# A change to a kernel

A Trainium2 kernel in raw Bass for eight cores. Each change is traced through the code before it is run; then its result is given, and at the end why.

## The inputs

From the reference program:

~~~python
kernel_name = 'mk_adaln_d1_jaxref_1024_43c8be'
def setup_inputs(seed: int = 0):
    np.random.seed(seed)
    _w = jnp.asarray
    def _L0_attn_setup():
        import jax, jax.numpy as jnp
        import numpy as np
        D_MODEL, N_HEADS, N_KV, HEAD_DIM, D_LAT = (1024, 8, 2, 128, 32)
        N_REP = N_HEADS // N_KV
        B, T = (2, 2048)
        key = jax.random.key(seed)
        ks = jax.random.split(key, 8)
        s = lambda fan_in: 1.0 / np.sqrt(fan_in)
        return {'x': jax.random.normal(ks[0], (B, T, D_MODEL), jnp.float32), 'wq': jax.random.normal(ks[1], (D_MODEL, N_HEADS * HEAD_DIM), jnp.float32) * s(D_MODEL), 'wk_down': jax.random.normal(ks[2], (D_MODEL, N_KV * D_LAT), jnp.float32) * s(D_MODEL), 'wv_down': jax.random.normal(ks[3], (D_MODEL, N_KV * D_LAT), jnp.float32) * s(D_MODEL), 'wk_up': jax.random.normal(ks[4], (D_LAT, HEAD_DIM), jnp.float32) * s(D_LAT), 'wv_up': jax.random.normal(ks[5], (D_LAT, HEAD_DIM), jnp.float32) * s(D_LAT), 'wo': jax.random.normal(ks[6], (N_HEADS * HEAD_DIM, D_MODEL), jnp.float32) * s(N_HEADS * HEAD_DIM)}
    _L0_attn_in = _L0_attn_setup()
    def _L0_ffn_setup():
        import jax, jax.numpy as jnp
        import numpy as np
        TOP_K = 2
        key = jax.random.key(seed)
        ks = jax.random.split(key, 8)
        B, T, D, H, E = (2, 2048, 1024, 512, 8)
        s = 1.0 / np.sqrt(D)
        return {'x': jax.random.normal(ks[0], (B, T, D), dtype=jnp.float32), 'W_g': jax.random.normal(ks[1], (D, E), dtype=jnp.float32) * s, 'W_gate': jax.random.normal(ks[2], (E, D, H), dtype=jnp.float32) * s, 'W_up': jax.random.normal(ks[3], (E, D, H), dtype=jnp.float32) * s, 'W_down': jax.random.normal(ks[4], (E, H, D), dtype=jnp.float32) * (1.0 / np.sqrt(H)), 'W_shared_gate': jax.random.normal(ks[5], (D, H), dtype=jnp.float32) * s, 'W_shared_up': jax.random.normal(ks[6], (D, H), dtype=jnp.float32) * s, 'W_shared_down': jax.random.normal(ks[7], (H, D), dtype=jnp.float32) * (1.0 / np.sqrt(H))}
    _L0_ffn_in = _L0_ffn_setup()
    _L0_c = _w((lambda *s: np.random.randn(*s).astype(np.float32) * 0.05)(8, 1024))
    _L0_wmod = _w((lambda *s: np.random.randn(*s).astype(np.float32) * 0.05)(1024, 6 * 1024) * (1024 ** -0.5))
    _d = {
        "L0_attn_x": _L0_attn_in["x"],
        "L0_attn_wq": _L0_attn_in["wq"],
        "L0_attn_wk_down": _L0_attn_in["wk_down"],
        "L0_attn_wv_down": _L0_attn_in["wv_down"],
        "L0_attn_wk_up": _L0_attn_in["wk_up"],
        "L0_attn_wv_up": _L0_attn_in["wv_up"],
        "L0_attn_wo": _L0_attn_in["wo"],
        "L0_ffn_W_g": _L0_ffn_in["W_g"],
        "L0_ffn_W_gate": _L0_ffn_in["W_gate"],
        "L0_ffn_W_up": _L0_ffn_in["W_up"],
        "L0_ffn_W_down": _L0_ffn_in["W_down"],
        "L0_ffn_W_shared_gate": _L0_ffn_in["W_shared_gate"],
        "L0_ffn_W_shared_up": _L0_ffn_in["W_shared_up"],
        "L0_ffn_W_shared_down": _L0_ffn_in["W_shared_down"],
        "L0_c": _L0_c,
        "L0_wmod": _L0_wmod,
    }
    _x0 = _d["L0_attn_x"]
    _d["L0_attn_x"] = jax.random.normal(jax.random.fold_in(jax.random.key(seed), 1), (8, 2048, 1024), dtype=_x0.dtype)
    del _x0
    return _d
~~~

## The kernel

This version passes the check below. Parts that the changes do not touch are left out, as marked.

~~~python
import numpy as np
import ml_dtypes
from contextlib import ExitStack
import concourse.bass as bass
import concourse.mybir as mybir
from concourse.bass_utils import run_bass_kernel_spmd
F32 = mybir.dt.float32
BF16 = mybir.dt.bfloat16
AX = mybir.AxisListType.X
ALU = mybir.AluOpType
ACT = mybir.ActivationFunctionType
T = 2048
D = 1024
NQT = T // 128
NDC = D // 128
LAT = 32
E = 8
NE = E + 1
HE = 512
# ... lines 20 to 23 left out
NXR = 8
# ... lines 25 to 31 stand in the diff
def units_to(c):
    return sum(4 * (4 * b + 4) for b in range(c))
# ... lines 34 to 37 left out
def phys(e):
    return 0 if e == E else (e + 1) % 8
def prep_rows(c):
    s = [("st", i) for i in range(4 * c, 4 * c + 4)] + [("rs", c)]
    return s + [("n1", i) for i in range(4 * c, 4 * c + 4)]
# ... lines 43 to 49 left out
    return s
# ... lines 51 to 63 stand in the diff
    for n, u in enumerate(units):
# ... lines 65 to 69 left out
def weave(main, extra):
    s, k = [], 0
    for n, x in enumerate(main):
        s.append(x)
        is_open = x[0] == "pj" and x[3] < 3
        while k < len(extra) * (n + 1) // len(main) and not (is_open and extra[k][0] in ("mr", "wo")):
            s.append(extra[k])
            k += 1
    return s + extra[k:]
def with_weights(s, w):
    return spread(s, w) if w else s
def loads(pages, experts):
    return [("w", e, k) for k in pages for e in experts if not (e == E and k >= 16)]
def attention(c):
    s = []
    for u in range(units_to(c), units_to(c + 1)):
        s.append(("u", u))
        for back in (3,):
            v = u - back
            if v >= 0 and UNITS[v][2] == 4 * UNITS[v][0] + 3:
                s.append(("nz", UNITS[v][0], UNITS[v][1]))
    return s
def merge(units, pieces):
    heads = []
    for x in units:
        if x[0] == "u":
            heads.append([x])
        else:
            heads[-1].append(x)
    s, k = [], 0
    for n, h in enumerate(heads):
        s += h
        upto = len(pieces) * (n + 1) // len(heads)
# ... lines 103 to 136 stand in the diff
    s = [("ml", 0), ("ml", 1)] + [("lx", i) for i in range(8)] + [("ml", 2)] + [("lx", i) for i in range(8, 12)]
    s += [("ml", 3)] + [("lx", i) for i in range(12, 16)] + [("ml", 4), ("ml", 5)]
    s += [("ma", 0, 0), ("wup", 0)] + [("ma", 0, k) for k in range(1, 8)]
    for dc in range(NDC + 1):
# ... lines 141 to 146 left out
    rows = [[("mr", m, 0), ("mr", m, 1)] for m in range(6)]
# ... lines 148 to 210 stand in the diff
                for k in range(1, 4):
                    at[x[:3] + (k,)] = at[x]
    return at
def build_program():
# ... lines 215 to 221 left out
    dwo = nc.dram_tensor("wo", [D, D], F32, kind="ExternalInput")
    dwg = nc.dram_tensor("w_g", [D, E], F32, kind="ExternalInput")
    dwgate = nc.dram_tensor("w_gate", [E, D, HE], F32, kind="ExternalInput")
    dwup = nc.dram_tensor("w_up", [E, D, HE], F32, kind="ExternalInput")
    dwdown = nc.dram_tensor("w_down", [E, HE, D], F32, kind="ExternalInput")
    dwsg = nc.dram_tensor("w_sg", [D, HE], F32, kind="ExternalInput")
    dwsu = nc.dram_tensor("w_su", [D, HE], F32, kind="ExternalInput")
# ... lines 229 to 231 left out
    d_h2 = nc.dram_tensor("h2_rows", [T, D], BF16, kind="Internal")
    dy = nc.dram_tensor("y", [T + 128, D], F32, kind="ExternalOutput")
# ... lines 234 to 253 left out
    with ctx:
        def sb(name, shape, dt):
            return nc.alloc_sbuf_tensor(name, shape, dt)
        def sem(name):
            return ctx.enter_context(nc.semaphore(name))
        base, _top = nc.bump_sbuf(220800)
        def at(name, shape, dt, off):
            return nc.alloc_sbuf_tensor_at(name, shape, dt, offset=base + off)
        w_k = [at("w_%d" % k, [128, 8, 512], BF16, 8192 * k) for k in range(24)]
        def low(name, shape, dt, page, off=0):
            return at(name, shape, dt, 8192 * page + off)
        def high(name, shape, dt, page, off=0):
            return at(name, shape, dt, 8192 * page + 4096 + off)
        wm = low("wm", [128, 8, 2 * D], F32, 0)
        xr = low("xr", [128, NXR, 2 * D], F32, 8)
# ... lines 269 to 272 left out
        ones32 = high("ones32", [128, 128], F32, 3, 2048)
# ... lines 274 to 280 stand in the diff
        wkv_bf = high("wkv_bf", [128, NDC, 128], BF16, 9)
# ... lines 282 to 297 left out
        rfac = high("rfac", [128, 512], F32, 13, 2048)
# ... lines 299 to 305 stand in the diff
        wg_bf = high("wg_bf", [128, NDC, 8], BF16, 23, 2560)
# ... lines 307 to 314 stand in the diff
        r_v = high("r_v", [128, NT, E], F32, 23, 1536)
# ... lines 316 to 318 left out
        gbv = at("gbv", [128, D], BF16, 196608)
        identb = at("identb", [128, 128], BF16, 198656)
# ... lines 321 to 324 left out
        idx_g = at("idx_g", [128, NR], mybir.dt.int32, 199712)
        idx_s = at("idx_s", [128, 2, NR], mybir.dt.int32, 199168)
        w_slot = at("w_slot", [128, NR], F32, 200032)
        w_addr = at("w_addr", [128, NR], mybir.dt.int32, 200192)
        xg = at("xg", [128, 2, D], BF16, 200448)
# ... lines 330 to 333 left out
        yb = at("yb", [128, 2, D], F32, 212736)
# ... lines 335 to 349 left out
        r_pad = high("r_pad", [128, NR], F32, 8, 3008)
# ... lines 351 to 358 stand in the diff
        rr = at("rr", [128, 512], F32, 210688)
        sp = [ctx.enter_context(nc.psum_tensor("sp%d" % i, [128, 2, 512], F32)) for i in range(2)]
        ps = [sp[i // 2][:, i % 2, :] for i in range(4)]
        ps += [ctx.enter_context(nc.psum_tensor("ps%d" % i, [128, 512], F32))[:, :] for i in range(4, 8)]
        psb = [p.bitcast(BF16) for p in ps]
        d_const, d_id, d_c = sem("d_const"), sem("d_id"), sem("d_c")
        d_x = [sem("d_x%d" % k) for k in range(NXR)]
        d_mod = [sem("d_mod%d" % k) for k in range(8)]
        d_wup, d_kd, d_kv = sem("d_wup"), sem("d_kd"), sem("d_kv")
        d_wq = [sem("d_wq%d" % k) for k in range(8)]
# ... lines 369 to 379 stand in the diff
        d_wm = [sem("d_w_" + m) for m in ("gate", "up", "down")]
        d_sc = [sem("d_sc%d" % k) for k in range(2)]
        p_mod, p_wup = sem("p_mod"), sem("p_wup")
        p_wqt, p_wqm, p_wo, p_tr = sem("p_wqt"), sem("p_wqm"), sem("p_wo"), sem("p_tr")
# ... lines 384 to 389 stand in the diff
        v_macc, v_mod, v_wup, v_wo = sem("v_macc"), sem("v_mod"), sem("v_wup"), sem("v_wo")
        v_st, v_hT, v_proj = sem("v_st"), sem("v_hT"), sem("v_proj")
        v_k2, v_knm, v_q2, v_kvb = sem("v_k2"), sem("v_knm"), sem("v_q2"), sem("v_kvb")
# ... lines 393 to 402 stand in the diff
        SCHED = schedule()
        XB = banks(SCHED)
# ... lines 405 to 416 left out
        with nc.Block() as block:
            @block.sync
            def _(sync):
# ... lines 420 to 430 left out
                def load_wsd(n):
# ... lines 432 to 434 left out
                    if n >= 2:
                        sync.wait_ge(g_wsd, n - 1)
                    c, dch = n // 2, n % 2
                    sync.dma_start(out=wsd_in[n % 2][:], in_=dwsd[128 * c:128 * (c + 1), 512 * dch:512 * (dch + 1)]
                                   ).then_inc(d_wsd[n % 2], 16)
# ... lines 440 to 479 stand in the diff
# ... lines 480 to 482 left out
                    elif kind == "lws":
# ... lines 484 to 498 stand in the diff
            @block.gpsimd
            def _(gpsimd):
                gpsimd.dma_start(out=wk_in[:], in_=dwkd.ap().rearrange("(p k) n -> p k n", k=8)).then_inc(d_kd, 16)
                gpsimd.dma_start(out=wv_bf[:], in_=dwvd.ap().rearrange("(p k) n -> p k n", k=8)).then_inc(d_kv, 16)
                gpsimd.dma_start(out=wg_bf[:], in_=dwg.ap().rearrange("(p k) n -> p k n", k=8)).then_inc(d_kv, 16)
# ... lines 504 to 523 left out
                def normalise1(i):
# ... lines 525 to 527 left out
# ... lines 528 to 533 stand in the diff
# ... lines 534 to 536 left out
# ... lines 537 to 561 stand in the diff
                    elif k == 15:
# ... lines 563 to 580 stand in the diff
                    if e == E:
                        done = d_ws
                    elif e == 7:
                        done = d_w7
                    gpsimd.dma_start(out=w_k[k][:, phys(e), :], in_=src).then_inc(done, 16)
                def scale_wsd(n):
# ... lines 587 to 590 left out
                    cols = slice(512 * (n % 2), 512 * (n % 2 + 1))
                    gpsimd.tensor_tensor(w_k[16 + n][:, phys(E), :], wsd_in[n % 2][:], gbv[:, cols],
                                         ALU.mult).then_inc(g_wsd, 1)
                def weight_parts():
                    gpsimd.wait_ge(v_hot, 1)
                    for q in range(4):
                        hot = r_map[q][:, :, 2, :]
                        for k in range(3):
# ... lines 599 to 625 stand in the diff
                    kind, n = item[0], item[1]
# ... lines 627 to 638 left out
                    elif kind == "s_d":
# ... lines 640 to 646 stand in the diff
                freed = {}
                def claim(b):
                    if b in freed:
                        pe.wait_ge(*freed.pop(b))
                def wup():
# ... lines 652 to 756 left out
                def scores(u):
# ... lines 758 to 764 left out
                    for hh in range(2):
                        claim(2 * (u % 2) + hh)
# ... lines 767 to 773 stand in the diff
                        for hh in range(2):
                            t = pe.matmul(sp[u % 2][:, hh, 0:128], identb[:], masked[:], start=False, stop=True,
                                          skip_group_check=True)
                    t.then_inc(p_s, 1)
# ... lines 778 to 814 left out
                def router(i):
                    pe.wait_ge(v_xr, i + 1)
# ... lines 817 to 826 stand in the diff
                    cols = r_sx[:].rearrange("p a b -> p (a b)")
# ... lines 828 to 835 left out
                def slot_map():
# ... lines 837 to 844 left out
                    t.then_inc(p_map, 1)
# ... lines 846 to 865 stand in the diff
# ... lines 866 to 868 left out
                def load_place(t):
                    k = t % 2
                    if w_place[k] is not None:
# ... lines 872 to 890 stand in the diff
                        m = expert_mm(t, ps[0][:, :], xT[t % 2][:, dc, :], dc, dc == 0, dc == NDC - 1)
# ... lines 892 to 898 stand in the diff
                        m = expert_mm(t, ps[1][:, :], xT[t % 2][:, dc, :], 8 + dc, dc == 0, dc == NDC - 1)
                    m.then_inc(p_u, 1)
                    freed[1] = (v_act, t + 1)
                def act_transpose(t):
# ... lines 903 to 908 left out
                    freed[5] = (a_aT, t + 1)
# ... lines 910 to 917 stand in the diff
                        for hc in range(4):
                            m = expert_mm(t, ps[6 + dch][:, :], actT[:, t % 2, hc, :],
                                          16 + 2 * hc + dch, hc == 0, hc == 3)
                        m.then_inc(p_dn, 1)
                        freed[6 + dch] = (v_y, 2 * t + dch + 1)
                for item in SCHED:
# ... lines 924 to 952 left out
                    elif kind == "xr":
# ... lines 954 to 959 stand in the diff
# ... lines 960 to 971 left out
            def _(vec):
# ... lines 973 to 1030 left out
                    vec.tensor_tensor(wo_pk[:, grp, cols], ps[XB[("wo", grp, dch)]], gbv[:, cols], ALU.mult).then_inc(v_wo, 1)
# ... lines 1032 to 1046 left out
                    vec.tensor_scalar(hT_at(dc, 512 * c, 512), psb[XB[("tr", c, q)]][:, 512:1024], ca_col[:, dc:dc + 1],
                                      sa_col[:, dc:dc + 1], ALU.mult, ALU.add).then_inc(v_hT, 1)
# ... lines 1049 to 1104 left out
                def normalise(i):
# ... lines 1106 to 1117 left out
                    vec.wait_ge(v_ln, i + 1)
                    vec.wait_ge(g_rstd, i + 1)
                    vec.scalar_tensor_tensor(h2o[:, i % 2, :], lnt[:], st_mv[:, i, 1:2], sab[:], ALU.mult,
                                             ALU.add).then_inc(v_h2, 1)
                def router_copy(i):
# ... lines 1123 to 1131 stand in the diff
                def per_tile(v):
                    return v[:, :, None].to_broadcast([128, NT, E])
                def top_sub():
                    vec.wait_ge(v_lg, NT)
                    vec.wait_ge(v_h2, NT)
# ... lines 1137 to 1139 left out
                def top_two():
# ... lines 1141 to 1147 left out
                    for k, sel in enumerate((r_s1, r_s2)):
# ... lines 1149 to 1153 left out
                        if k == 0:
                            then(vec.scalar_tensor_tensor(r_p[:], sel[:], -2.0, r_p[:], ALU.mult, ALU.add))
# ... lines 1156 to 1163 stand in the diff
                    then(vec.tensor_tensor(rf, wf, r_hi[:, 0, :], ALU.subtract))
# ... lines 1165 to 1203 left out
                def slot_tables():
# ... lines 1205 to 1221 left out
                    then(vec.tensor_scalar(r_ex[:, 2, :], r_ex[:, 0, :], float(E - 1), 1.0, ALU.min, ALU.add))
# ... lines 1223 to 1228 stand in the diff
                    if t:
# ... lines 1230 to 1252 stand in the diff
                vec.memset(wq_aug[1][:], 0.0).then_inc(v_init, 1)
# ... lines 1254 to 1258 left out
                for item in SCHED:
# ... lines 1260 to 1298 left out
                    elif kind == "s_d":
# ... lines 1300 to 1305 stand in the diff
                        down(n)
            @block.scalar
            def _(act):
# ... lines 1309 to 1394 left out
                def x_copy(t):
                    act.wait_ge(p_xt, t + 1)
                    if t >= 2:
                        act.wait_ge(p_u, t - 1)
                    act.copy(xT[t % 2][:].rearrange("p a b -> p (a b)"), psb[4]).then_inc(a_xt, 1)
                def act_copy(t):
                    act.wait_ge(p_at, t + 1)
# ... lines 1402 to 1413 stand in the diff
# ... lines 1414 to 1425 left out
                    elif kind == "u":
# ... lines 1427 to 1432 stand in the diff
                        hot_rows()
# ... lines 1434 to 1447 left out
    shared = {
        "wq": f32(inputs["L0_attn_wq"]),
        "wk_down": f32(inputs["L0_attn_wk_down"]),
        "wv_down": f32(inputs["L0_attn_wv_down"]),
        "wk_up": f32(inputs["L0_attn_wk_up"]),
        "wv_up": f32(inputs["L0_attn_wv_up"]),
# ... lines 1454 to 1473 left out
~~~

## The check

Each version is built for the chip and then run in the instruction-level simulator with its race detector on. The run must end, and the outputs must be finite and agree with the reference within bounds. A version can fail by a data race, a semaphore race, a deadlock, NaN or inf, wrong values, a read of memory that it has not written, or a refusal by the build. The simulator fills memory that was never written with NaN and refuses most reads of bytes that still belong to an earlier tile.

## Change 1, to the kernel above

~~~diff
--- before.py
+++ after.py
@@ -25,7 +25,7 @@
 NT = T // 128
 NR = 39
 NV = 6
-NX = 4
+NX = 6
 UNITS = [(c, p, j) for c in range(4) for p in range(4) for j in range(4 * c + 4)]
 UNO = {u: n for n, u in enumerate(UNITS)}
 NU = len(UNITS)
@@ -51,13 +51,17 @@
 def post(i):
     ahead = [("ldx", i + 2)] if i + 2 < NT else []
     return [ahead + [("out", i, 0), ("out", i, 1)], [("stat", i)], [("n", i)], [("xr", i)], [("rt", i)]]
-def post_run(tiles):
+def shared(t):
+    return [[("sg", t)], [("su", t)], [("sa", t)], [("sd", t, 0), ("sd", t, 1)]]
+def steps(posts, shares):
     s = []
-    for step in range(2 * len(tiles) + 5):
-        for n, i in enumerate(tiles):
-            k = step - 2 * n
-            if 0 <= k < 5:
-                s += post(i)[k]
+    for step in range(2 * NT + 12):
+        for i in posts:
+            if 0 <= step - 2 * i < 5:
+                s += post(i)[step - 2 * i]
+        for t in shares:
+            if 0 <= step - 2 * t - 4 < 4:
+                s += shared(t)[step - 2 * t - 4]
     return s
 def spread(units, pieces):
     s, k = [], 0
@@ -103,34 +107,21 @@
         s += pieces[k:upto]
         k = upto
     return s
-SLOT = {t: t % 4 if t < 12 else t % 2 for t in range(NT)}
-EARLIER = {t: [b for b in range(t) if SLOT[b] == SLOT[t]] for t in range(NT)}
-USES = [sum(SLOT[t] == k for t in range(NT)) for k in range(4)]
-def shared_tile(t):
-    s = [("g", t)]
+USES = [sum(t % NX == k for t in range(NT)) for k in range(NX)]
+def routed_tile(t):
+    s = []
+    if t + 2 < NR:
+        s.append(("gat", t + 2))
+    s.append(("g", t))
     if t:
         s.append(("at", t - 1))
     s.append(("u2", t))
-    if t + 1 < NT:
+    if t + 1 < NR:
         s.append(("xt", t + 1))
     if t:
         s.append(("dn", t - 1))
-    if t + 3 < NT:
-        s.append(("lh", t + 3))
-    if 2 < t + 2 < 14:
-        s.append(("ly", t + 2))
-    if t in (13, 14):
-        s.append(("ly", t + 1))
     return s
-def routed_tile(t):
-    s = []
-    if t + 2 < NT + NR:
-        s.append(("gat", t + 2))
-    s += [("g", t), ("at", t - 1), ("u2", t)]
-    if t + 1 < NT + NR:
-        s.append(("xt", t + 1))
-    s.append(("dn", t - 1))
-    return s
+HELD = 10
 LOW = (8, 0, 1, 2)
 UPP = (3, 4, 5, 6)
 def schedule():
@@ -148,63 +139,44 @@
     fold = [("wo", g, d) for g in range(2) for d in range(2)]
     s += prep_rows(0) + prep_turn(0) + weave(prep_project(0), prep_rows(1))
     f = weave(prep_turn(1) + prep_project(1), sums[2] + rows[2] + fold)
-    f = with_weights(weave(f, prep_rows(2)), [("lwo", h) for h in range(8)] + loads((15, 16, 17), UPP) + loads((16, 17), LOW))
+    f = with_weights(weave(f, prep_rows(2)), [("lwo", h) for h in range(8)] + loads((15, 16), UPP) + loads((16, 17), LOW))
     s += merge(attention(0), f)
     f = weave(prep_turn(2) + prep_project(2), sums[3] + rows[3] + sums[4] + rows[4])
     f = with_weights(weave(f, prep_rows(3)), loads((18, 19), LOW) + loads((8, 9, 10, 11), LOW))
     s += merge(attention(1), f)
     f = weave(prep_turn(3) + prep_project(3), sums[5] + rows[5])
     f = with_weights(f, loads((12, 13, 14, 15), LOW) + loads((20, 21), LOW))
-    f += [("ldx", 0), ("ldx", 1)] + with_weights(post_run(range(0, 3)), loads((22, 23), LOW) + loads((6, 14), UPP))
-    s += merge(attention(2), f)
-    f = with_weights(post_run(range(3, 12)), loads(range(8), LOW) + loads((0,), UPP))
     w = [("lws", 0), ("lws", 1)]
     for n in range(8):
         w += [("wsd", n)] + ([("lws", n + 2)] if n < 6 else [])
-    f = weave(f, w) + loads((12, 13), UPP)
+    f += [("ldx", 0), ("ldx", 1)] + with_weights(weave(steps(range(0, 3), ()), w), loads(range(8), (E,)) + loads((22, 23), LOW))
+    s += merge(attention(2), f)
+    f = with_weights(steps(range(3, 12), range(0, HELD)), loads(range(8), LOW[1:])) + loads((12, 13), UPP)
     s += merge(attention(3), f)
     s += [("pv", NU - 2), ("pv", NU - 1), ("nz", 3, 3), ("tail", 0)]
-    s += [("lh", 0), ("lh", 1), ("lh", 2), ("ly", 0), ("ly", 1), ("ly", 2)]
-    rest = {n: [] for n in range(-1, NT)}
-    for n, i in enumerate(range(12, 16)):
-        for k in range(5):
-            rest[n - 1 + (k + 1) // 2 if k else n - 1] += post(i)[k]
-    s += rest[-1]
-    s.append(("xt", 0))
-    early = loads((20, 21, 22, 4, 5), UPP)
-    late = loads((7, 9, 10, 11, 18, 19, 8, 23, 1, 2, 3), UPP)
-    for t in range(NT):
-        s += shared_tile(t)
-        s += rest[t]
-        if t == 4:
-            s += [("s_a", 0), ("s_b", 0)] + early
-        if t == 5:
-            s += [("s_c", 0), ("s_d", 0)]
-        if t == 7:
-            s.append(("s_e", 0))
-        if t == 8:
-            s.append(("s_f", 0))
-        if t >= 8:
-            s += late[:7]
-            del late[:7]
-    s += [("gat", NT), ("gat", NT + 1), ("xt", NT)]
+    s += with_weights(steps(range(12, 16), (HELD, HELD + 1)), loads((1, 2, 3), UPP))
+    s += [("s_a", 0), ("s_b", 0)] + loads((22, 11, 5), UPP)
+    rest = [sum(shared(t), []) for t in range(HELD + 2, NT)]
+    s += rest[0] + [("s_c", 0), ("s_d", 0)] + loads((0, 6, 14), UPP)
+    s += rest[1] + rest[2] + loads((18, 4, 19), UPP) + rest[3] + [("s_e", 0), ("s_f", 0)]
+    s += loads((20, 17, 21, 7, 9, 10), UPP) + [("gat", 0), ("gat", 1), ("xt", 0)] + loads((8, 23), UPP)
     last = [("w", 7, k) for k in range(24)]
-    for t in range(NT, NT + NR):
+    for t in range(NR):
         s += routed_tile(t)
-        if t > NT:
+        if t:
             s += last[:2]
             del last[:2]
-    s += [("at", NT + NR - 1), ("dn", NT + NR - 1)]
+    s += [("at", NR - 1), ("dn", NR - 1)]
     return s
 def banks(sched):
-    rings = ((0, 1, 2, 3, 4, 5, 6, 7), (6, 7), (2, 3))
+    rings = ((0, 1, 2, 3, 4, 5, 6, 7), (6, 7), (0, 1, 4, 5, 6, 7))
     phase, n, at = 0, 0, {}
     for x in sched:
         if x[0] in ("u", "tail"):
             new = 1 if x[0] == "u" else 2
             if new != phase:
                 phase, n = new, 0
-        if x[0] in ("wup", "wqt", "wqf", "mc", "mr", "wo", "tr", "kn", "qn", "out", "xr", "rt") or (x[0] == "pj" and x[3] == 0):
+        if x[0] in ("wup", "wqt", "wqf", "mc", "mr", "wo", "tr", "kn", "qn", "out", "xr", "rt", "sg", "su", "sa", "sd") or (x[0] == "pj" and x[3] == 0):
             at[x] = rings[phase][n % len(rings[phase])]
             n += 1
             if x[0] == "pj":
@@ -274,7 +246,7 @@
         wupT = high("wupT", [128, 2, 32], BF16, 3, 2560)
         k2 = high("k2", [128, 512], BF16, 3, 2688)
         wq_aug = [high("wq_aug%d" % h, [128, 4, 4, 128], BF16, 4 + h) for h in range(2)]
-        xTr = [high("xTr%d" % k, [128, NDC, 128], BF16, 4, 2048 * k) for k in range(2)]
+        xTr = [high("xTr%d" % k, [128, NDC, 128], BF16, (4, 17, 0)[k // 2], 2048 * (k % 2)) for k in range(NX)]
         h2o = high("h2o", [128, 2, D], BF16, 5)
         acc = [high("acc%d" % m, [128, D], F32, pg) for m, pg in enumerate((6, 17, 6, 14, 6, 14))]
         z_sb = [high("z_sb%d" % k, [128, T], BF16, 7 + k) for k in range(2)]
@@ -299,7 +271,7 @@
         wk_in = high("wk_in", [128, NDC, 64], BF16, 16)
         wku_s = high("wku_s", [32, 2, 128], F32, 15)
         wo_in = high("wo_in", [128, 4, 4 * D], BF16, 18)
-        xw = [high("xw%d" % k, [128, D], F32, 18 + k) for k in range(NX)]
+        xw = [high("xw%d" % k, [128, D], F32, (18, 19, 20, 21, 6, 14)[k]) for k in range(NX)]
         ca1 = high("ca1", [128, D], F32, 22)
         sab = high("sab", [128, D], BF16, 23)
         lg = high("lg", [128, NT, E], F32, 23, 2048)
@@ -307,8 +279,9 @@
         st_bn = high("st_bn", [128, 2, 2, 6], F32, 23, 2688)
         st_mv = high("st_mv", [128, NT, 2], F32, 23, 2784)
         st_l = high("st_l", [128, NQT, 4], F32, 23, 3040)
-        r_map = [high("r_map%d" % k, [128, 8, NV, NR], BF16, pg) for k, pg in enumerate((7, 9, 10, 11))]
-        r_col = [high("r_col%d" % k, [128, NT, 128], BF16, 18 + k) for k in range(2)]
+        r_map = [at("r_map%d" % k, [128, 8, NV, NR], BF16, 200448 + 3744 * k) for k in range(3)]
+        r_map.append(high("r_map3", [128, 8, NV, NR], BF16, 7))
+        r_col = [high("r_col%d" % k, [128, NT, 128], BF16, 9 + k) for k in range(2)]
         r_p = high("r_p", [128, NT, E], F32, 23)
         r_s1 = high("r_s1", [128, NT, E], F32, 23, 512)
         r_s2 = high("r_s2", [128, NT, E], F32, 23, 1024)
@@ -351,8 +324,9 @@
         r_ex = high("r_ex", [128, 3, NR], F32, 8, 3168)
         nb = at("nb", [128, 4, D], BF16, 212736)
         pT = at("pT", [128, 4, 2, 512], BF16, 200448)
-        h_rows = [xg[:, 0, :], xg[:, 1, :]] + [high("h_rows%d" % k, [128, D], BF16, 1, 2048 * (k - 2))[:, :] for k in (2, 3)]
-        y_rows = [yb[:, 0, :], yb[:, 1, :]] + [high("y_rows%d" % k, [128, D], F32, k)[:, :] for k in (2, 3)]
+        th = [at("th%d" % k, [128, HE], F32, 212736 + 2048 * k) for k in range(2)]
+        act_h = [at("act_h%d" % k, [128, HE], BF16, 216832 + 1024 * k) for k in range(2)]
+        actT_h = [at("actT_h%d" % k, [128, 4, 128], BF16, 218880 + 1024 * k) for k in range(2)]
         nln = at("nln", [8, 512], F32, 208640)
         bbf = at("bbf", [8, 512], BF16, 210688)
         rl = at("rl", [128, 512], F32, 208640)
@@ -369,11 +343,8 @@
         d_wo = [sem("d_wo%d" % k) for k in range(2)]
         d_bound = [sem("d_bound%d" % k) for k in range(2)]
         d_xw = [sem("d_xw%d" % k) for k in range(NX)]
-        d_x1 = [sem("d_x1%d" % k) for k in range(NX)]
         d_h2w = [sem("d_h2w%d" % k) for k in range(2)]
-        d_hg = [sem("d_hg%d" % k) for k in range(4)]
-        d_yl = [sem("d_yl%d" % k) for k in range(4)]
-        d_y = [sem("d_y%d" % k) for k in range(4)]
+        d_y = [sem("d_y%d" % k) for k in range(NX)]
         d_xg = [sem("d_xg%d" % k) for k in range(2)]
         d_wsd = [sem("d_wsd%d" % k) for k in range(2)]
         d_ws, d_w7 = sem("d_ws"), sem("d_w7")
@@ -384,6 +355,7 @@
         p_proj, p_nrm = sem("p_proj"), sem("p_nrm")
         p_s, p_pv, p_out = sem("p_s"), sem("p_pv"), sem("p_out")
         p_xr, p_rt, p_rank, p_map = sem("p_xr"), sem("p_rt"), sem("p_rank"), sem("p_map")
+        p_sg, p_su, p_sa, p_sd = sem("p_sg"), sem("p_su"), sem("p_sa"), sem("p_sd")
         p_xt, p_g, p_u, p_at, p_dn = sem("p_xt"), sem("p_g"), sem("p_u"), sem("p_at"), sem("p_dn")
         v_self, v_init = sem("v_self"), sem("v_init")
         p_row, v_row = sem("p_row"), sem("v_row")
@@ -393,10 +365,12 @@
         v_z, v_x1, v_xr, v_h2 = sem("v_z"), sem("v_x1"), sem("v_xr"), sem("v_h2")
         v_mv, v_ln, v_lg = sem("v_mv"), sem("v_ln"), sem("v_lg")
         v_sub, v_top, v_hot, v_tab = sem("v_sub"), sem("v_top"), sem("v_hot"), sem("v_tab")
+        v_sg, v_su, v_sd = sem("v_sg"), sem("v_su"), sem("v_sd")
         v_act, v_y = sem("v_act"), sem("v_y")
         a_c, a_n1, a_hT = sem("a_c"), sem("a_n1"), sem("a_hT")
         a_wqT, a_wq, a_proj, a_bd = sem("a_wqT"), sem("a_wq"), sem("a_proj"), sem("a_bd")
         a_exp, a_ln, a_rd, a_rexp, a_silu = sem("a_exp"), sem("a_ln"), sem("a_rd"), sem("a_rexp"), sem("a_silu")
+        a_th, a_sT = sem("a_th"), sem("a_sT")
         a_xt, a_aT, a_hot = sem("a_xt"), sem("a_aT"), sem("a_hot")
         g_rs1, g_rstd, g_n1 = sem("g_rs1"), sem("g_rstd"), sem("g_n1")
         g_wsd, g_part = sem("g_wsd"), sem("g_part")
@@ -440,40 +414,17 @@
                 def load_x(i):
                     if i == 0:
                         sync.wait_ge(p_wo, 4)
+                    elif i == 4:
+                        sync.wait_ge(p_row, 8)
                     if i >= NX:
-                        sync.wait_ge(d_x1[i % NX], 16 * (i // NX))
-                        sync.wait_ge(v_ln, i - NX + 1)
+                        sync.wait_ge(d_y[i % NX], 16 * (i // NX))
                     sync.dma_start(out=xw[i % NX][:], in_=dx[128 * i:128 * (i + 1), :]).then_inc(d_xw[i % NX], 16)
-                def store_x1(i):
-                    sync.wait_ge(v_x1, 2 * (i + 1))
-                    sync.dma_start(out=dy[128 * i:128 * (i + 1), :], in_=xw[i % NX][:]).then_inc(d_x1[i % NX], 16)
                 def store_h2(i):
                     sync.wait_ge(v_h2, i + 1)
                     sync.dma_start(out=d_h2[128 * i:128 * (i + 1), :], in_=h2o[:, i % 2, :]).then_inc(d_h2w[i % 2], 16)
-                def load_h2(t):
-                    k = SLOT[t]
-                    if EARLIER[t]:
-                        sync.wait_ge(p_xt, EARLIER[t][-1] + 1)
-                    elif k < 2:
-                        sync.wait_ge(p_pv, NU)
-                    else:
-                        sync.wait_ge(p_s, NU)
-                    sync.wait_ge(d_h2w[t % 2], 16 * (t // 2 + 1))
-                    sync.dma_start(out=h_rows[k], in_=d_h2[128 * t:128 * (t + 1), :]).then_inc(d_hg[k], 16)
-                def load_y(t):
-                    k = SLOT[t]
-                    if EARLIER[t]:
-                        sync.wait_ge(d_y[k], 16 * len(EARLIER[t]))
-                    elif k < 2:
-                        sync.wait_ge(p_tr, 16)
-                    else:
-                        sync.wait_ge(p_pv, NU)
-                    sync.wait_ge(d_x1[t % NX], 16 * (t // NX + 1))
-                    sync.dma_start(out=y_rows[k], in_=dy[128 * t:128 * (t + 1), :]).then_inc(d_yl[k], 16)
                 def store_y(t):
-                    k = SLOT[t]
-                    sync.wait_ge(v_y, 2 * (t + 1))
-                    sync.dma_start(out=dy[128 * t:128 * (t + 1), :], in_=y_rows[k]).then_inc(d_y[k], 16)
+                    sync.wait_ge(v_sd, 2 * (t + 1))
+                    sync.dma_start(out=dy[128 * t:128 * (t + 1), :], in_=xw[t % NX][:]).then_inc(d_y[t % NX], 16)
                 for item in SCHED:
                     kind, n = item[0], item[1]
                     if kind == "ml":
@@ -484,15 +435,9 @@
                         load_wsd(n)
                     elif kind == "ldx":
                         load_x(n)
-                    elif kind == "stat":
-                        store_x1(n)
                     elif kind == "n":
                         store_h2(n)
-                    elif kind == "lh":
-                        load_h2(n)
-                    elif kind == "ly":
-                        load_y(n)
-                    elif kind == "dn" and n < NT:
+                    elif kind == "sd" and item[2] == 1:
                         store_y(n)
                 for dch in range(2):
                     sync.wait_ge(d_sc[dch], 16 * NR)
@@ -528,6 +473,8 @@
                     gpsimd.wait_ge(p_tr, 4 * (i // 4))
                     gpsimd.tensor_scalar(nb[:, i % 4, :], xr[:, i % NXR, 0:D], st_l[:, i, 2:3], st_l[:, i, 3:4],
                                          ALU.mult, ALU.add).then_inc(g_n1, 1)
+                wsg_k = dwsg.ap().rearrange("(p k) n -> k p n", k=8)
+                wsu_k = dwsu.ap().rearrange("(p k) n -> k p n", k=8)
                 def weights(e, k):
                     if e in (8, 0, 1, 2):
                         if k < 8:
@@ -537,25 +484,26 @@
                         else:
                             gpsimd.wait_ge(p_proj, 6 * ((k - 16) // 2 + 1))
                     elif e == 7:
-                        gpsimd.wait_ge(p_dn, 2 * NT)
-                    elif k == 0:
-                        gpsimd.wait_ge(p_s, units_to(3))
-                    elif k == 1:
-                        gpsimd.wait_ge(p_xt, 12)
-                    elif k in (2, 3):
-                        gpsimd.wait_ge(d_y[k], 16 * USES[k])
-                    elif k in (7, 9, 10, 11, 18, 19):
-                        gpsimd.wait_ge(p_map, 1)
-                    elif k == 4:
-                        gpsimd.wait_ge(p_rt, NT)
+                        gpsimd.wait_ge(p_sd, 2 * NT)
+                    elif k in (0, 4, 17):
+                        gpsimd.wait_ge(p_su, {0: 12, 4: 14, 17: 16}[k])
+                    elif k in (1, 2):
+                        gpsimd.wait_ge(p_s, NU)
+                    elif k == 3:
+                        gpsimd.wait_ge(p_pv, NU)
                     elif k == 5:
                         gpsimd.wait_ge(p_xr, NT)
                         for b in range(2):
                             gpsimd.wait_ge(d_h2w[b], 16 * (NT // 2))
-                    elif k in (6, 14):
-                        gpsimd.wait_ge(p_row, 8)
+                    elif k in (18, 19, 20, 21, 6, 14):
+                        x = (18, 19, 20, 21, 6, 14).index(k)
+                        gpsimd.wait_ge(d_y[x], 16 * USES[x])
+                    elif k in (7, 9, 10):
+                        gpsimd.wait_ge(p_map, 1)
                     elif k in (8, 23):
                         gpsimd.wait_ge(v_tab, 1)
+                    elif k == 11:
+                        gpsimd.wait_ge(v_h2, NT)
                     elif k in (12, 13):
                         gpsimd.wait_ge(g_wsd, 8)
                         gpsimd.wait_ge(v_row, 8)
@@ -563,18 +511,13 @@
                         gpsimd.wait_ge(p_wup, 1)
                     elif k == 16:
                         gpsimd.wait_ge(v_kvb, 1)
-                    elif k == 17:
-                        gpsimd.wait_ge(p_mod, 2)
-                    elif k in (20, 21):
-                        gpsimd.wait_ge(d_x1[k - 18], 16 * (NT // NX))
-                        gpsimd.wait_ge(v_ln, NT)
                     elif k == 22:
                         gpsimd.wait_ge(v_ln, NT)
                     rows = slice(128 * (k % 8), 128 * (k % 8 + 1))
                     if k < 8:
-                        src, done = (dwsg if e == E else dwgate[e])[rows, :], d_wm[0]
+                        src, done = wsg_k[k] if e == E else dwgate[e][rows, :], d_wm[0]
                     elif k < 16:
-                        src, done = (dwsu if e == E else dwup[e])[rows, :], d_wm[1]
+                        src, done = wsu_k[k - 8] if e == E else dwup[e][rows, :], d_wm[1]
                     else:
                         hc, dch = (k - 16) // 2, k % 2
                         src, done = dwdown[e, 128 * hc:128 * (hc + 1), 512 * dch:512 * (dch + 1)], d_wm[2]
@@ -599,27 +542,26 @@
                             part = r_hi[:, k, 8 * q:8 * q + 8, None].to_broadcast([128, 8, NR])
                             gpsimd.tensor_tensor(r_map[q][:, :, 3 + k, :], hot, part, ALU.mult).then_inc(g_part, 1)
                 def gather(t):
-                    r = t - NT
-                    if r == 0:
+                    if t == 0:
                         gpsimd.wait_ge(v_tab, 1)
                         for k in range(2):
                             gpsimd.wait_ge(d_h2w[k], 16 * (NT // 2))
-                    gpsimd.wait_ge(p_xt, t - 1)
+                    elif t >= 2:
+                        gpsimd.wait_ge(p_xt, t - 1)
                     gpsimd.indirect_dma_start(xg[:, t % 2, :], None, d_h2[:, :],
-                                              bass.IndirectOffsetOnAxis(ap=idx_g[:, r:r + 1], axis=0)
+                                              bass.IndirectOffsetOnAxis(ap=idx_g[:, t:t + 1], axis=0)
                                               ).then_inc(d_xg[t % 2], 16)
                 dy_half = dy.ap().rearrange("t (h c) -> (t h) c", h=2)
                 def add_routed(t):
-                    r = t - NT
-                    if r == 0:
-                        for x in range(4):
+                    if t == 0:
+                        for x in range(NX):
                             gpsimd.wait_ge(d_y[x], 16 * USES[x])
                     for dch in range(2):
                         cols = slice(512 * dch, 512 * (dch + 1))
                         gpsimd.wait_ge(v_y, 2 * t + dch + 1)
-                        if r:
-                            gpsimd.wait_ge(d_sc[dch], 16 * r)
-                        gpsimd.indirect_dma_start(dy_half[:, :], bass.IndirectOffsetOnAxis(ap=idx_s[:, dch, r:r + 1], axis=0),
+                        if t:
+                            gpsimd.wait_ge(d_sc[dch], 16 * t)
+                        gpsimd.indirect_dma_start(dy_half[:, :], bass.IndirectOffsetOnAxis(ap=idx_s[:, dch, t:t + 1], axis=0),
                                                   yb[:, t % 2, cols], None, compute_op=ALU.add
                                                   ).then_inc(d_sc[dch], 16)
                 for item in SCHED:
@@ -640,7 +582,7 @@
                         weight_parts()
                     elif kind == "gat":
                         gather(n)
-                    elif kind == "dn" and n >= NT:
+                    elif kind == "dn":
                         add_routed(n)
             @block.tensor
             def _(pe):
@@ -767,7 +709,7 @@
                     q0 = D * p // 2 + lo % 512
                     for hh in range(2):
                         dst = sp[u % 2][:, hh, 0:w]
-                        rows = slice(64 * hh, 64 * hh + 33)
+                        rows = slice(64 * hh, 64 * hh + 64)
                         t = pe.matmul(dst, k_aug[rows, 128 * j:128 * (j + 1)], q_aug[rows, c % 2, q0:q0 + w],
                                       start=True, stop=True)
                     if j >= 4 * c:
@@ -817,10 +759,49 @@
                     b = XB[("rt", i)]
                     claim(b)
                     for dc in range(NDC):
-                        t = pe.matmul(ps[b][:, 0:8], xTr[i % 2][:, dc, :], wg_bf[:, dc, :],
+                        t = pe.matmul(ps[b][:, 0:8], xTr[i % NX][:, dc, :], wg_bf[:, dc, :],
                                       start=(dc == 0), stop=(dc == NDC - 1))
                     t.then_inc(p_rt, 1)
                     freed[b] = (v_lg, i + 1)
+                def shared_gate(t):
+                    if t == 0:
+                        pe.wait_ge(d_ws, 256)
+                    pe.wait_ge(v_xr, t + 1)
+                    b = XB[("sg", t)]
+                    claim(b)
+                    for dc in range(NDC):
+                        m = pe.matmul(ps[b], xTr[t % NX][:, dc, :], w_k[dc][:, phys(E), :], start=(dc == 0), stop=(dc == NDC - 1))
+                    m.then_inc(p_sg, 1)
+                    freed[b] = (v_sg, t + 1)
+                def shared_up(t):
+                    b = XB[("su", t)]
+                    claim(b)
+                    for dc in range(NDC):
+                        m = pe.matmul(ps[b], xTr[t % NX][:, dc, :], w_k[8 + dc][:, phys(E), :],
+                                      start=(dc == 0), stop=(dc == NDC - 1))
+                    m.then_inc(p_su, 1)
+                    freed[b] = (v_su, t + 1)
+                def shared_transpose(t):
+                    pe.wait_ge(v_su, t + 1)
+                    b = XB[("sa", t)]
+                    claim(b)
+                    for hc in range(4):
+                        m = pe.transpose(psb[b][:, 128 * hc:128 * (hc + 1)], act_h[t % 2][:, 128 * hc:128 * (hc + 1)],
+                                         identb[:])
+                    m.then_inc(p_sa, 1)
+                    freed[b] = (a_sT, t + 1)
+                def shared_down(t, dch):
+                    if dch == 0:
+                        pe.wait_ge(a_sT, t + 1)
+                    if t == 0:
+                        pe.wait_ge(g_wsd, 8)
+                    b = XB[("sd", t, dch)]
+                    claim(b)
+                    for hc in range(4):
+                        m = pe.matmul(ps[b], actT_h[t % 2][:, hc, :], w_k[16 + 2 * hc + dch][:, phys(E), :],
+                                      start=(hc == 0), stop=(hc == 3))
+                    m.then_inc(p_sd, 1)
+                    freed[b] = (v_sd, 2 * t + dch + 1)
                 def rank():
                     pe.wait_ge(v_top, 1)
                     claim(3)
@@ -846,20 +827,14 @@
                     freed[2] = (v_tab, 1)
                 w_reg, w_place, w_twice = [None, None], [None, None], [None, None]
                 def x_transpose(t):
-                    if t < NT:
-                        pe.wait_ge(d_hg[SLOT[t]], 16 * (len(EARLIER[t]) + 1))
-                        rows = h_rows[SLOT[t]]
-                    else:
-                        pe.wait_ge(d_xg[t % 2], 16 * ((t - NT) // 2 + 1))
-                        rows = xg[:, t % 2, :]
+                    pe.wait_ge(d_xg[t % 2], 16 * (t // 2 + 1))
+                    rows = xg[:, t % 2, :]
                     claim(4)
                     for dc in range(NDC):
                         m = pe.transpose(psb[4][:, 128 * dc:128 * (dc + 1)], rows[:, 128 * dc:128 * (dc + 1)], identb[:])
                     m.then_inc(p_xt, 1)
                     freed[4] = (a_xt, t + 1)
                 def expert_mm(t, dst, lhsT, k, start, stop):
-                    if t < NT:
-                        return pe.matmul(dst, lhsT, w_k[k][:, phys(E), :], start=start, stop=stop)
                     place = w_place[t % 2]
                     byte = pe.to_reg(place * 2 + (base + 8192 * k))
                     m = pe.matmul(dst, lhsT, w_k[k][:].rearrange("p a b -> p (a b)")[:, bass.ds(place, 512)],
@@ -872,19 +847,16 @@
                         pe.free_register(w_twice[k])
                         pe.free_register(w_reg[k])
                     w_reg[k] = pe.alloc_register("w_place%d" % t)
-                    pe.reg_load(w_reg[k], w_addr[0:1, t - NT:t - NT + 1])
+                    pe.reg_load(w_reg[k], w_addr[0:1, t:t + 1])
                     w_place[k] = pe.snap(w_reg[k], donate=True, min_val=0, max_val=7 * 512)
                     w_twice[k] = pe.to_reg(w_place[k] * 2)
                 def gate(t):
                     if t == 0:
-                        pe.wait_ge(d_ws, 256)
-                    if t == NT:
                         pe.wait_ge(d_wm[0], 7 * 8 * 16)
                         pe.wait_ge(v_tab, 1)
-                    if t == NT + 16:
+                    if t == 16:
                         pe.wait_ge(d_w7, 24 * 16)
-                    if t >= NT:
-                        load_place(t)
+                    load_place(t)
                     pe.wait_ge(a_xt, t + 1)
                     claim(0)
                     for dc in range(NDC):
@@ -892,7 +864,7 @@
                     m.then_inc(p_g, 1)
                     freed[0] = (a_silu, t + 1)
                 def up(t):
-                    if t == NT:
+                    if t == 0:
                         pe.wait_ge(d_wm[1], 7 * 8 * 16)
                     claim(1)
                     for dc in range(NDC):
@@ -910,8 +882,6 @@
                 def down(t):
                     pe.wait_ge(a_aT, t + 1)
                     if t == 0:
-                        pe.wait_ge(g_wsd, 8)
-                    if t == NT:
                         pe.wait_ge(d_wm[2], 7 * 8 * 16)
                     for dch in range(2):
                         claim(6 + dch)
@@ -954,6 +924,14 @@
                         router_transpose(n)
                     elif kind == "rt":
                         router(n)
+                    elif kind == "sg":
+                        shared_gate(n)
+                    elif kind == "su":
+                        shared_up(n)
+                    elif kind == "sa":
+                        shared_transpose(n)
+                    elif kind == "sd":
+                        shared_down(n, item[2])
                     elif kind == "s_c":
                         rank()
                     elif kind == "s_e":
@@ -1123,9 +1101,12 @@
                     vec.wait_ge(p_xr, i + 1)
                     if i == 0:
                         vec.wait_ge(p_proj, 24)
-                    if i >= 2:
-                        vec.wait_ge(p_rt, i - 1)
-                    vec.tensor_copy(xTr[i % 2][:].rearrange("p a b -> p (a b)"), psb[XB[("xr", i)]]).then_inc(v_xr, 1)
+                    elif i == 4:
+                        vec.wait_ge(p_s, units_to(3))
+                    if i >= NX:
+                        vec.wait_ge(p_rt, i - NX + 1)
+                        vec.wait_ge(p_su, i - NX + 1)
+                    vec.tensor_copy(xTr[i % NX][:].rearrange("p a b -> p (a b)"), psb[XB[("xr", i)]]).then_inc(v_xr, 1)
                 def logits(i):
                     vec.wait_ge(p_rt, i + 1)
                     vec.tensor_copy(lg[:, i, :], ps[XB[("rt", i)]][:, 0:8]).then_inc(v_lg, 1)
@@ -1156,8 +1137,6 @@
                     vec.tensor_tensor(r_sx[:, 1:NT + 1, :], r_s1[:], r_s2[:], ALU.add).then_inc(v_top, 1)
                 def one_hots():
                     vec.wait_ge(p_pv, NU)
-                    for x in range(2):
-                        vec.wait_ge(d_x1[x], 16 * (NT // NX))
                     tiles, first, last = r_cnt[:, 0, :], r_cnt[:, 1, :], r_cnt[:, 2, :]
                     wf, rf = r_w[:].rearrange("p a b -> p (a b)"), r_res[:].rearrange("p a b -> p (a b)")
                     then(vec.tensor_copy(r_hi[:, 0, :], wf))
@@ -1223,6 +1202,22 @@
                     then(vec.scalar_tensor_tensor(r_ex[:, 0, :], r_ex[:, 2, :], 512.0, r_ex[:, 1, :],
                                                   ALU.mult, ALU.add))
                     vec.tensor_copy(w_addr[:], r_ex[:, 0, :]).then_inc(v_tab, 1)
+                def shared_gated(t):
+                    k = t % 2
+                    vec.wait_ge(a_th, t + 1)
+                    vec.scalar_tensor_tensor(th[k][:], th[k][:], 1.0, ps[XB[("sg", t)]], ALU.add,
+                                             ALU.mult).then_inc(v_sg, 1)
+                    vec.wait_ge(v_sg, t + 1)
+                    vec.wait_ge(p_su, t + 1)
+                    if t >= 2:
+                        vec.wait_ge(p_sa, t - 1)
+                    vec.scalar_tensor_tensor(act_h[k][:], th[k][:], 0.5, ps[XB[("su", t)]], ALU.mult,
+                                             ALU.mult).then_inc(v_su, 1)
+                def shared_add(t, dch):
+                    cols = slice(512 * dch, 512 * (dch + 1))
+                    vec.wait_ge(p_sd, 2 * t + dch + 1)
+                    vec.tensor_tensor(xw[t % NX][:, cols], xw[t % NX][:, cols], ps[XB[("sd", t, dch)]],
+                                      ALU.add).then_inc(v_sd, 1)
                 def gated(t):
                     vec.wait_ge(a_silu, t + 1)
                     vec.wait_ge(p_u, t + 1)
@@ -1230,23 +1225,15 @@
                         vec.wait_ge(p_at, t)
                     vec.tensor_tensor(act_s[:], ps[1][:, :], silu_s[:], ALU.mult).then_inc(v_act, 1)
                 def down(t):
-                    r = t - NT
-                    if r < 0:
-                        vec.wait_ge(d_yl[SLOT[t]], 16 * (len(EARLIER[t]) + 1))
-                    elif r < 2:
+                    if t == 0:
                         vec.wait_ge(v_tab, 1)
-                        vec.wait_ge(d_y[r], 16 * USES[r])
                     for dch in range(2):
                         cols = slice(512 * dch, 512 * (dch + 1))
-                        if r > 1:
-                            vec.wait_ge(d_sc[dch], 16 * (r - 1))
+                        if t > 1:
+                            vec.wait_ge(d_sc[dch], 16 * (t - 1))
                         vec.wait_ge(p_dn, 2 * t + dch + 1)
-                        if t < NT:
-                            row = y_rows[SLOT[t]][:, cols]
-                            vec.tensor_tensor(row, row, ps[6 + dch][:, :], ALU.add).then_inc(v_y, 1)
-                        else:
-                            vec.scalar_tensor_tensor(yb[:, t % 2, cols], ps[6 + dch][:, :], w_slot[:, r:r + 1],
-                                                     gbv[:, cols], ALU.mult, ALU.mult).then_inc(v_y, 1)
+                        vec.scalar_tensor_tensor(yb[:, t % 2, cols], ps[6 + dch][:, :], w_slot[:, t:t + 1],
+                                                 gbv[:, cols], ALU.mult, ALU.mult).then_inc(v_y, 1)
                 vec.memset(ones32[:], 1.0)
                 vec.memset(onesb[:], 1.0)
                 vec.memset(wq_aug[0][:], 0.0)
@@ -1300,6 +1287,10 @@
                         one_hots()
                     elif kind == "s_f":
                         slot_tables()
+                    elif kind == "su":
+                        shared_gated(n)
+                    elif kind == "sd":
+                        shared_add(n, item[2])
                     elif kind == "u2":
                         gated(n)
                     elif kind == "dn":
@@ -1402,12 +1393,20 @@
                     if t >= 2:
                         act.wait_ge(p_dn, 2 * (t - 1))
                     act.copy(actT[:, t % 2, :, :].rearrange("p a b -> p (a b)"), psb[5][:, 0:512]).then_inc(a_aT, 1)
+                def shared_tanh(t):
+                    act.wait_ge(p_sg, t + 1)
+                    if t >= 2:
+                        act.wait_ge(v_su, t - 1)
+                    act.activation(th[t % 2][:], ps[XB[("sg", t)]], ACT.Tanh, scale=0.5).then_inc(a_th, 1)
+                def shared_copy(t):
+                    act.wait_ge(p_sa, t + 1)
+                    if t >= 2:
+                        act.wait_ge(p_sd, 2 * (t - 1))
+                    act.copy(actT_h[t % 2][:].rearrange("p a b -> p (a b)"), psb[XB[("sa", t)]][:, 0:512]).then_inc(a_sT, 1)
                 def gate(t):
                     act.wait_ge(p_g, t + 1)
                     if t:
                         act.wait_ge(v_act, t)
-                    else:
-                        act.wait_ge(v_z, 16)
                     act.activation(silu_s[:], ps[0][:, :], ACT.Silu).then_inc(a_silu, 1)
                 for item in SCHED:
                     kind, n = item[0], item[1]
@@ -1427,6 +1426,10 @@
                         exponent(n)
                     elif kind == "nz":
                         factors(n, item[2])
+                    elif kind == "sg":
+                        shared_tanh(n)
+                    elif kind == "sa":
+                        shared_copy(n)
                     elif kind == "s_b":
                         top_exp()
                     elif kind == "s_d":
~~~

### Trace

1. Hunks in order.
- `NX` 4 to 6: `xw`, `d_xw`, `d_y`, `xTr` rings.
- `shared(t)` and `steps(posts, shares)` replace `post_run`; items `sg`, `su`, `sa`, `sd` are new.
- `shared_tile`, `SLOT` and `EARLIER` go; `routed_tile` counts from 0; `HELD = 10`.
- `schedule()`: shared tiles 0 to 9 move into attention(3), `wsd` moves into attention(2), and the weight loads are re-ordered.
- `banks`: third ring becomes (0,1,4,5,6,7); the new items take ring banks.
- Memory: `xTr` on high pages 4, 17, 0; `xw` 4 and 5 on pages 6 and 14; `r_map` 0 to 2 from 200448 on and `r_map3` on high page 7; `r_col` on pages 9 and 10; `th`, `act_h`, `actT_h` from 212736 on.
- Semaphores: `d_x1`, `d_hg`, `d_yl` go; `p_sg`, `p_su`, `p_sa`, `p_sd`, `v_sg`, `v_su`, `v_sd`, `a_th`, `a_sT` come.
- Sync and gpsimd: x1 is no longer stored and reloaded; the guards in `weights` change; shared gate and up rows use the `(p k)` layout.
- PE: score rows widen from 33 to 64; four shared functions are added. Vector: `shared_gated`, `shared_add`. Scalar: `shared_tanh`, `shared_copy`.

2. `xw` ring. Does `load_x(i)` for i >= 6 meet a store already issued? `ldx i` is in `post(i-2)[0]`, step 2i-4; `sd(i-6)` is at step 2(i-6)+4+3 = 2i-5. So `d_y[i % NX] >= 16*(i // NX)` has its store earlier on sync. For i = 15: step 26 against `sd(9)` at step 25. First uses: tiles 0 to 3 after `p_wo` 4, tiles 4 and 5 after `p_row` 8, the old guard of upper pages 6 and 14. Closed.

3. `xTr` ring. `xr(6)` waits for `p_rt` 1 and `p_su` 1, so router, gate and up of tile 0 have read slot 0. `xr(15)` waits for count 10, tile 9. Slot 4 waits for `p_s >= units_to(3)`, the guard formerly used for upper page 0. The releases `{0: 12, 4: 14, 17: 16}` match the last tiles in each pair of slots: 10/11, 12/13, 14/15. Closed.

4. Weight loads. Upper pages over all lists: 15,16; 12,13; 1,2,3; 22,11,5; 0,6,14; 18,4,19; 20,17,21,7,9,10; 8,23. That is all 24, so the `7 * 8 * 16` waits are reachable. Expert 7 waits for `p_sd` 32, which 16 tiles with two increments each reach, and its 24 pieces are issued at tiles 1 to 12, before the wait at tile 16. Lower pages 0 to 23 are also complete. Closed.

5. Space. `actT_h1` ends at 218880 + 2048 = 220928 and `yb` ends at 212736 + 8192 = 220928, so the top does not move. `r_map` 2 ends at 200448 + 3*3744 = 211680, below 212736. No growth.

6. Score rows. `rows = slice(64 * hh, 64 * hh + 64)` newly reads rows 33 to 63 and 97 to 127 of `k_aug` and `q_aug`. Who writes them? `wq_aug` is zeroed whole, which suggests zeros in q. The writes of `k_aug` and `q_aug` are left out, so this stays open and is not decided here.

7. Order of the shared items in attention(3), where `steps(range(3, 12), range(0, HELD))` runs. By hand:
- step 4: `sg 0`; step 5: `su 0`.
- step 6: post 3 gives `ldx 5, out(3,0), out(3,1)`; shares give `sa 0` (index 2), then `sg 1` (index 0).
- step 7: post 3 gives `stat 3`; shares give `sd(0,0), sd(0,1)` (index 3), then `su 1` (index 1).

Shares run in ascending t inside a step, so both `sd` of tile t-1 stand before `su t`.

8. Banks for that stretch. A "u" item has set phase 1, ring (6, 7). The items that take a ring bank, in order: `sg 0` = A, `su 0` = B, `out(3,0)` = A, `out(3,1)` = B, `sa 0` = A, `sg 1` = B, `sd(0,0)` = A, `sd(0,1)` = B. Attention items `u`, `pv` and `nz` are not in the list that advances n. So `sd(0,1)` has the bank of `sg 1`. The absolute value of A does not matter, as the ring has two entries.

9. Who frees bank B between them? `shared_gate(1)` sets `freed[b] = (v_sg, t + 1)`, that is `v_sg >= 2`. `shared_down(0, 1)` then runs `claim(b)`, which does `pe.wait_ge(*freed.pop(b))`. The tensor queue stops there until `v_sg` reaches 2, before the matmul that would give `p_sd` 2.

10. Where is `v_sg` raised to 2? Only in `shared_gated(1)`: `vec.scalar_tensor_tensor(th[k][:], ...).then_inc(v_sg, 1)`. Vector calls it at `elif kind == "su": shared_gated(n)`, and there is no vector call at `sg`. Vector walks the same `SCHED`, so before `su 1` it must pass `sd(0,1)`, whose `shared_add(0, 1)` begins with `vec.wait_ge(p_sd, 2 * t + dch + 1)` = 2.

11. Does anything let either side go on? PE at `sd(0,1)` needs `v_sg` 2. Vector at `sd(0,1)` needs `p_sd` 2 before it can issue the instruction that gives `v_sg` 2. The other increments of `p_sd` are later PE items and cannot come past a blocked tensor queue. The Trainium skill's Big Picture page says that each engine has its own instruction stream and that they synchronize only through semaphores, so no other path releases the pair. Scalar can finish `shared_tanh(1)`, but `a_th` frees neither side. The left-out body of `spread` may insert weight loads; they increment neither semaphore.

12. Was tile 0 free of this? `su 0` follows `sg 0` directly, and vector passes `shared_gated(0)` before `out(3,0)` claims bank A. The first cycle is therefore at tile 1. A middle tile such as t = 5 repeats it in another form: `sg 5` = B, `xr 6` = A, `sd(4,0)` = B again needs `v_sg` 6 before `su 5`. With the six banks of the third ring there is room, but that phase comes only after `tail`.

13. Remaining places. `lws 2` waits for `g_wsd` 1 and `wsd 0` is before it, so sync does not stop there. The `yb` overlay with `th` is ordered: `down(0)` on vector waits for `p_dn`, later on PE than every `p_sa` and `p_sd`, and vector has already waited for each `a_th`. `r_map` lies over `pT` and `xg`; `one_hots` waits for `p_pv >= NU` and the first gather waits for `v_tab`. These close.

14. Weighing. The certain fault is the cycle of steps 8 to 11: PE holds `sd(0,1)` for `v_sg` 2 while vector holds `shared_add(0,1)` for `p_sd` 2, on every schedule. The wider score rows come earlier in the run but are only a possibility, as their initialisation is left out. The forecast is a hang inside attention(3).

Verdict before the run: it deadlocks (chance of passing: 5 in 100).

### Result

The version deadlocked.

~~~text
DeadlockException: Deadlock detected!
simulate(): machine quiescent with 5 timeline(s) still parked — deadlock:
  Core 0: PE waits for DVE, DVE waits for PE.
  Core 0: PE is stuck at I-3396 (EventSemaphore, just before kernel.py:801): v_sg (Sem209) is 1 and must be >= 2. DVE I-9271 (TensorScalarPtr, kernel.py:1208) would add 1, but comes 3 instructions after I-9268, where DVE is stuck; 14 more instructions would add to it.
  Core 0: DVE is stuck at I-9268 (EventSemaphore, just before kernel.py:1219): p_sd (Sem177) is 1 and must be >= 2. PE I-3400 (Matmult, kernel.py:801) would add 1, but comes 4 instructions after I-3396, where PE is stuck; 30 more instructions would add to it.
  Core 0: ACT is stuck at I-10785 (EventSemaphore, just before kernel.py:1369): p_s (Sem167) is 101 and must be >= 102. PE I-3404 (Matmult, kernel.py:713) would add 1, but comes 8 instructions after I-3396, where PE is stuck; 58 more instructions would add to it.
  Core 0: SP is stuck at I-332 (EventSemaphore, just before kernel.py:427): v_sd (Sem211) is 1 and must be >= 2. DVE I-9269 (TensorTensor, kernel.py:1219) would add 1, but comes 1 instruction after I-9268, where DVE is stuck; 30 more instructions would add to it.
  Core 0: PL is stuck at I-662 (EventSemaphore, just before kernel.py:468): v_mv (Sem202) is 4 and must be >= 5. DVE I-9296 (TensorScalarPtr, kernel.py:1082) would add 1, but comes 28 instructions after I-9268, where DVE is stuck; 11 more instructions would add to it.
~~~

## Trying a fix

Steps 8 to 11 found this fault: PE stands before kernel.py:801, the down matmuls, with `v_sg` 1 of 2, and DVE stands in `shared_add(0, 1)` with `p_sd` 1 of 2. The repair has to raise `v_sg` at `sg`, before DVE meets `sd` of the tile before. Splitting `shared_gated` there keeps the schedule and both banks.

~~~diff
--- before.py
+++ after.py
@@ -1208,4 +1208,6 @@
                     vec.scalar_tensor_tensor(th[k][:], th[k][:], 1.0, ps[XB[("sg", t)]], ALU.add,
                                              ALU.mult).then_inc(v_sg, 1)
+                def shared_product(t):
+                    k = t % 2
                     vec.wait_ge(v_sg, t + 1)
                     vec.wait_ge(p_su, t + 1)
@@ -1288,6 +1290,8 @@
                     elif kind == "s_f":
                         slot_tables()
+                    elif kind == "sg":
+                        shared_gated(n)
                     elif kind == "su":
-                        shared_gated(n)
+                        shared_product(n)
                     elif kind == "sd":
                         shared_add(n, item[2])
~~~

At `sg` Vector needs only `a_th`, which Scalar gives at the same item, so every new ring item is released by its own item. The `th` slot stays guarded: `shared_tanh(t)` waits for `v_su` t - 1, given by the second half. No memory or count changes. What remains is what no finished run has checked: the earlier `wsd` pieces, the overlays at pages 0, 17 and 200448, and score rows 33 to 63. Those rest partly on left-out lines, so a pass is likely but not sure. Chance of passing: 71 in 100.

The patched version passed the check.

The pass confirms that freeing the `sg` bank at `sg` ends the hang; the patched version was not run on a chip. The patch cures the fault. It gives up one freedom: Vector's work between `sg` and `su`, such as the `sd` adds of the tile before, now queues behind its wait for `a_th` at `sg`. The fix text says that the repair has to raise `v_sg` at `sg`, but that is not the only way: by the printed code, an order of items with `su` of tile t before `sd` of tile t - 1 would also let Vector raise `v_sg` in time (not run). The forecast's doubts about left-out lines did not show in this check, but no run tested those hunks alone.

## Why change 1 failed

A claim on a bank waits for the engine that reads it last, and that engine comes to the releasing instruction only in its own queue order. So the release must stand before any wait on a matmul that needs the claim. This comes from the code's queue orders and from the Trainium skill's Big Picture page: each engine runs its own stream, and they synchronize only through semaphores. Before the change the shared tiles used fixed banks, with bank 0 freed through `a_silu` by Scalar's `gate`. A chip would hang too (not run).

The trace in hindsight. The verdict was right, and steps 7 to 11 decided it. The totals agree as well: 1 + 1 + 14 gives 16 `v_sg` increments, and 1 + 1 + 30 gives the 32 `p_sd` increments of step 4.

Step 6 left the 64-row scores open on left-out lines. The patched version keeps those rows, so they do not fail this check. Step 13 named `pT` and `xg` under `r_map`; by the printed offsets it also covers `rl` and part of `rr`. The patched version keeps that layout too.

To carry over. When new work shares a small PSUM bank ring, replay the ring and check that the instruction freeing each bank stands, on its own engine, before any wait for the matmul that claims that bank next, or for work queued behind that matmul on the tensor engine.
